# A change to a kernel

A Trainium2 kernel in raw Bass. Each change is traced through the code before it is run; then its result is given, and at the end why.

## The inputs

From the reference program:

~~~python
kernel_name = 'mk_adaln_d2_jaxref_r8_0e26ff'
~~~

The reference program's inputs, by name, type and shape:

~~~text
L0_attn_x: float32 [4, 1024, 128]
L0_attn_W_in: float32 [128, 512]
L0_attn_b_in: float32 [512]
L0_attn_conv_w: float32 [256, 1, 4]
L0_attn_conv_b: float32 [256]
L0_attn_A: float32 [256, 16]
L0_attn_C: float32 [256, 16]
L0_attn_Dp: float32 [256]
L0_attn_W_out: float32 [256, 128]
L0_attn_b_out: float32 [128]
L0_ffn_w_ln1: float32 [128]
L0_ffn_Wq: float32 [128, 1024]
L0_ffn_Wkva: float32 [128, 48]
L0_ffn_Wkvb: float32 [16, 512]
L0_ffn_Wo: float32 [1024, 128]
L0_ffn_w_ln2: float32 [128]
L0_ffn_Wgate: float32 [128, 8]
L0_ffn_expert_bias: float32 [8]
L0_ffn_Wg: float32 [8, 128, 64]
L0_ffn_Wu: float32 [8, 128, 64]
L0_ffn_Wd: float32 [8, 64, 128]
L0_ffn_sWg: float32 [1, 128, 64]
L0_ffn_sWu: float32 [1, 128, 64]
L0_ffn_sWd: float32 [1, 64, 128]
L0_c: float32 [4, 128]
L0_wmod: float32 [128, 768]
L1_attn_Wd_q_w: float32 [128, 64]
L1_attn_Wd_q_b: float32 [64]
L1_attn_Wu_q_w: float32 [64, 128]
L1_attn_Wu_q_b: float32 [128]
L1_attn_Wq_r_w: float32 [64, 128]
L1_attn_Wq_r_b: float32 [128]
L1_attn_Wk_r_w: float32 [128, 128]
L1_attn_Wk_r_b: float32 [128]
L1_attn_Wd_kv_w: float32 [128, 64]
L1_attn_Wd_kv_b: float32 [64]
L1_attn_Wu_k_w: float32 [64, 128]
L1_attn_Wu_k_b: float32 [128]
L1_attn_Wu_v_w: float32 [64, 128]
L1_attn_Wu_v_b: float32 [128]
L1_attn_Wo_w: float32 [128, 128]
L1_attn_Wo_b: float32 [128]
L1_ffn_Wr: float32 [128, 8]
L1_ffn_W1: float32 [8, 128, 512]
L1_ffn_b1: float32 [8, 512]
L1_ffn_W2: float32 [8, 512, 128]
L1_ffn_b2: float32 [8, 128]
L1_ffn_fw1: float32 [128, 512]
L1_ffn_fb1: float32 [512]
L1_ffn_fw2: float32 [512, 128]
L1_ffn_fb2: float32 [128]
L1_c: float32 [4, 128]
L1_wmod: float32 [128, 768]
~~~

## The kernel

This version passes the check below. Parts that the changes do not touch are left out, as marked.

~~~python
import numpy as np
from contextlib import ExitStack, contextmanager
import concourse.bass as bass
from concourse import mybir
F32 = mybir.dt.float32
BF16 = mybir.dt.bfloat16
ALU = mybir.AluOpType
ACT = mybir.ActivationFunctionType
AX = mybir.AxisListType
B, T, D = 4, 1024, 128
N = B * T
E = 256
# ... lines 13 to 15 left out
NG = H // HG
CH = 512
# ... lines 18 to 28 left out
def batch(b, c=None):
    return slice(b * T, (b + 1) * T) if c is None else slice(b * T + c * CH, b * T + (c + 1) * CH)
# ... lines 31 to 33 left out
        ctx.sems = []
# ... lines 35 to 40 left out
def semaphore(nc, ctx, name):
    ctx.sems.append(nc.alloc_semaphore(name))
    return ctx.sems[-1]
def setup(nc, S, A):
    with stage(nc) as ctx:
# ... lines 46 to 50 left out
        ps = ctx.enter_context(nc.psum_tensor("ps_mod", [D, 2, 6, B], F32))
        loaded = semaphore(nc, ctx, "loaded")
        silu_done = semaphore(nc, ctx, "silu_done")
        mod_ready = semaphore(nc, ctx, "mod_ready")
        chain = semaphore(nc, ctx, "setup_chain")
        block = ctx.enter_context(nc.Block())
        @block.sync
        def _(sp):
            sp.dma_start(cT[:, 0, :], A["c0T"]).then_inc(loaded, 16)
            sp.dma_start(cT[:, 1, :], A["c1T"]).then_inc(loaded, 16)
            sp.dma_start(wm[:, 0, :], A["wmod0"]).then_inc(loaded, 16)
# ... lines 62 to 74 stand in the diff
        def _(pe):
            pe.wait_ge(silu_done, 1)
            for l in range(2):
                for j in range(6):
                    last = pe.matmul(ps[:, l, j, :], wm[:, l, j * D:(j + 1) * D], cs[:, l, :], start=True, stop=True)
            last.then_inc(mod_ready, 1)
        @block.vector
        def _(dve):
            n = 0
            def link(ins):
# ... lines 85 to 90 left out
            dve.tensor_copy(S.ident_bf[:, :], S.ident[:, :])
            dve.wait_ge(mod_ready, 1)
            link(dve.tensor_copy(S.mod[:, :, :, :], ps[:, :, :, :]))
            for l in range(2):
                for j in (1, 4):
                    link(dve.tensor_scalar_add(S.mod[:, l, j, :], S.mod[:, l, j, :], 1.0))
                for j in (2, 5):
                    g = S.mod[:, l, j, :]
                    link(dve.tensor_scalar(sign[:, :], g, 0.0, 2.0, ALU.is_ge, ALU.mult))
                    link(dve.tensor_scalar_add(sign[:, :], sign[:, :], -1.0))
# ... lines 101 to 118 stand in the diff
        mean, centered, squared, variance, deviation, inverted, spread, scaled, shifted = sems
        block = ctx.enter_context(nc.Block())
        @block.tensor
        def _(pe):
            for b in range(B):
                for c in range(2):
                    last = pe.matmul(ps[:, batch(b, c)], S.mean[:, :], S.xT[:, batch(b, c)], start=True, stop=True)
# ... lines 126 to 145 stand in the diff
                               bias=S.mod[:, l, shift, b:b + 1]).then_inc(shifted, 1)
        @block.vector
        def _(dve):
            for b in range(B):
                dve.wait_ge(mean, b + 1)
                dve.tensor_tensor(xc[:, batch(b)], S.xT[:, batch(b)], ps[:, batch(b)], ALU.subtract).then_inc(centered, 1)
            dve.wait_ge(deviation, 1)
            dve.reciprocal(rows[:, :], rows[:, :]).then_inc(inverted, 1)
            for b in range(B):
                dve.wait_ge(spread, b + 1)
                dve.scalar_tensor_tensor(out=S.hT[:, batch(b)], in0=xc[:, batch(b)], scalar=S.mod[:, l, scale, b:b + 1],
                                         in1=ps[:, batch(b)], op0=ALU.mult, op1=ALU.mult).then_inc(scaled, 1)
# ... lines 158 to 164 stand in the diff
        block = ctx.enter_context(nc.Block())
        @block.scalar
# ... lines 167 to 185 stand in the diff
            dve.reciprocal(rows[:, :], rows[:, :]).then_inc(inverted, 1)
            for b in range(B):
                dve.wait_ge(spread, b + 1)
                dve.scalar_tensor_tensor(out=dst[:, batch(b)], in0=src[:, batch(b)], scalar=S.vec(weight),
                                         in1=ps[:, batch(b)], op0=ALU.mult, op1=ALU.mult)
def recurrent(nc, S, A):
    PAD = 3
    with ExitStack() as outer:
        xconv = outer.enter_context(nc.sbuf_tensor("xconv", [128, 2, N], F32))
        sz = outer.enter_context(nc.sbuf_tensor("sz", [128, 2, N], F32))
# ... lines 196 to 198 left out
        hs = outer.enter_context(nc.sbuf_tensor("hs", [128, 1 + T], F32))
        with stage(nc) as ctx:
            W_in = ctx.enter_context(nc.sbuf_tensor("W_in", [D, 4 * 128], F32))
            xp = ctx.enter_context(nc.sbuf_tensor("xp", [128, 2, B, PAD + T], F32))
            ps = ctx.enter_context(nc.psum_tensor("ps_in", [128, 2, 2, T], F32))
            loaded = semaphore(nc, ctx, "ssm_loaded")
# ... lines 205 to 207 left out
            evacuated = semaphore(nc, ctx, "ssm_evacuated")
# ... lines 209 to 227 left out
            def _(pe):
                pe.wait_ge(in_loaded, 16)
                for r in range(2 * B):
# ... lines 231 to 233 left out
                    for m in range(2):
                        w = W_in[:, (2 * kind + m) * 128:(2 * kind + m + 1) * 128]
                        for c in range(2):
                            last = pe.matmul(ps[:, r % 2, m, c * CH:(c + 1) * CH], w, S.hT[:, batch(b, c)],
# ... lines 238 to 240 left out
            def _(act):
                act.wait_ge(padded, 1)
                for r in range(2 * B):
                    b, kind = r // 2, r % 2
                    act.wait_ge(projected, r + 1)
                    for m in range(2):
                        to = sz[:, m, batch(b)] if kind else xp[:, m, b, PAD:PAD + T]
                        act.activation(to, ps[:, r % 2, m, :], ACT.Sigmoid if kind else ACT.Identity,
                                       bias=S.vec("b_in", 2 * kind + m)).then_inc(evacuated, 1)
            @block.vector
            def _(dve):
                n = 0
                for b in range(B):
                    dve.wait_ge(evacuated, 4 * b + 2)
                    for k in range(PAD, -1, -1):
                        for m in range(2):
                            x, w, acc = xp[:, m, b, k:k + T], S.vec("conv_w", 4 * m + k), xconv[:, m, batch(b)]
# ... lines 258 to 264 left out
        with stage(nc) as ctx:
            ROUNDS, TOLERANCE, STEPS = 8, 1e-5, 64
# ... lines 267 to 271 left out
            driven, stepped = semaphore(nc, ctx, "ssm_driven"), semaphore(nc, ctx, "ssm_stepped")
# ... lines 273 to 277 left out
            def _(pe):
                for c in range(2):
                    for b in range(B):
                        for m in range(2):
                            last = pe.matmul(u[32 * b:32 * b + 32, c * CH:(c + 1) * CH], A_sb[:, m, :],
                                             xconv[:, m, batch(b, c)], start=(m == 0), stop=(m == 1))
# ... lines 284 to 311 left out
            def _(act):
# ... lines 313 to 319 left out
                with act.If(act.value_load(failed[0:1, 0:1], min_val=0, max_val=1) > 0):
                    act.sem_inc(stepped, 1)
                    with act.Fori(0, T // STEPS) as i:
                        for j in range(STEPS):
                            act.wait_ge(stepped, i * STEPS + (j + 1))
                            act.activation(hs[:, bass.ds(i * STEPS + (j + 1), 1)], u[:, bass.ds(i * STEPS + j, 1)], ACT.Tanh,
                                           bias=hs[:, bass.ds(i * STEPS + j, 1)]).then_inc(stepped, 1)
                act.drain()
        with stage(nc) as ctx:
            ps_y = ctx.enter_context(nc.psum_tensor("ps_y", [128, 2, T], F32))
# ... lines 330 to 357 left out
            def _(act):
                for b in range(B):
# ... lines 360 to 362 left out
                    act.activation(o[:, b % 2, :], ps_o[:, b % 2, :], ACT.Identity, bias=S.vec("b_out")).then_inc(biased, 1)
            @block.vector
            def _(dve):
                for b in range(B + 1):
# ... lines 367 to 375 left out
                    if b >= 1:
                        p = b - 1
                        dve.wait_ge(biased, b)
                        dve.scalar_tensor_tensor(out=S.xT[:, batch(p)], in0=o[:, p % 2, :], scalar=S.mod[:, 0, 2, p:p + 1],
                                                 in1=S.xT[:, batch(p)], op0=ALU.mult, op1=ALU.add).then_inc(added, 1)
def latent_weights(nc, ctx, S, A):
    def sb(name, shape):
        return ctx.enter_context(nc.sbuf_tensor("l_" + name, shape, F32))
    W = S.latent = State()
# ... lines 385 to 387 left out
    W.loaded = semaphore(nc, ctx, "l_weights_loaded")
    W.count = 10
def load_latent_weights(sp, S, A):
    W = S.latent
    for to, x in ((W.WqnT, "Wq_nT"), (W.Wo, "Wo0")):
        sp.dma_start(to[:, :, :], A[x].rearrange("(g p) d -> p g d", p=128)).then_inc(W.loaded, 16)
    sp.dma_start(W.WkvbD[:, :, :], A["WkvbD"].rearrange("p (g d) -> p g d", g=NG)).then_inc(W.loaded, 16)
    for to, x in ((W.Wk, "WkA"), (W.Wl, "Wkv_l"), (W.cos, "cosP"), (W.sin, "sinP"), (W.one_row, "one_row"), (W.mask, "mask_wide")):
        sp.dma_start(to[:, :], A[x]).then_inc(W.loaded, 16)
# ... lines 397 to 402 left out
def latent_scores(nc, S, A, xn):
    R, M, KT, NGR = 16, 17, T // 128, B * NG
    NQ, NOB, NB, PR, LEAD, NFIRST = 3, 6, 3, 4, 8, 6
    STEPS = [(c, kt, max(c * CH, kt * 128), (c + 1) * CH - max(c * CH, kt * 128)) for c in range(2) for kt in range(4 * c + 4)]
# ... lines 407 to 440 left out
    tiles = 0
# ... lines 442 to 450 left out
    def emitted(n, i):
# ... lines 452 to 458 left out
        total, at = sum(cost(u) for u in units[lo:hi]), lo
# ... lines 460 to 468 left out
    with stage(nc) as ctx:
# ... lines 470 to 473 left out
        W = S.latent
        Wq, Wk, Wl, Wvo, cos, sin, one_row, mask = W.Wq, W.Wk, W.Wl, W.Wvo, W.cos, W.sin, W.one_row, W.mask
        Q = [sb(f"Q{i}", [128, 2, T]) for i in range(NQ)]
        Qh = [sb(f"Qh{i}", [128, 2, T], BF16) for i in range(2)]
        Ql = [sb(f"Ql{i}", [128, 2, T], BF16) for i in range(2)]
        K = [sb(f"K{i}", [128, T]) for i in range(2)]
# ... lines 480 to 492 left out
        ps_t = ctx.enter_context(nc.psum_tensor("l_ps_t", [128, NB, CH], F32))
# ... lines 494 to 540 left out
        def _(pe):
            def tile(k):
                return ps_t[:, k % NB, :]
            def emit(u):
# ... lines 545 to 549 left out
                if kind == "max":
# ... lines 551 to 556 left out
                    for x, (q, k) in enumerate(((Qh, Kh), (Qh, Kl), (Ql, Kh))):
                        for a in range(2):
                            rows = slice(64 * a, 64 * a + 64)
# ... lines 560 to 577 left out
                else:
                    _, n, p, c = unit
                    h = (n % NG) * HG + 2 * p
                    pe.matmul(tile(t), Wq[:, h:h + 2, :].rearrange("d h r -> d (h r)"),
                              xn[:, batch(n // NG, c)], start=True, stop=True).then_inc(tile_ready, 1)
# ... lines 583 to 589 left out
            def scores(n, i, p):
# ... lines 591 to 597 left out
                for a in range(2):
                    rows = slice(64 * a, 64 * a + 64)
# ... lines 600 to 649 left out
        def _(act):
            act.wait_ge(absorbed, 1)
            act.activation(Wq[:, :, 0:32], ps_st[0][:, 0, :].rearrange("d (h r) -> d h r", r=32), ACT.Identity).then_inc(absorb_kept, 1)
            act.activation(Wvo[:, :, :].rearrange("p g d -> p (g d)"), ps_st[0][:, 1, :], ACT.Identity).then_inc(absorb_kept, 1)
            def turned(n):
# ... lines 655 to 657 left out
                act.activation(m_row[n % 2][:, :], ps_st[turn_item(n) % 2][0:4 * KT, 0, 0:128], ACT.Identity).then_inc(consumed, 1)
            def keep(n, c):
# ... lines 660 to 662 left out
                act.activation(o[n % NOB][:, c * CH:(c + 1) * CH], ps_o[:, :], ACT.Identity).then_inc(o_kept, 1)
            def halve(u):
# ... lines 665 to 668 left out
                if units[u][0] == "k":
                    act.activation(Kh[x % 2][:, cols], K[x % 2][:, cols], ACT.Identity).then_inc(halved, 1)
                else:
                    act.activation(Qh[x % 2][:, units[u][2], cols], Q[x % NQ][:, units[u][2], cols], ACT.Identity).then_inc(halved, 1)
# ... lines 673 to 744 left out
        def _(dve):
# ... lines 746 to 750 left out
            def take(u):
# ... lines 752 to 754 left out
                if kind == "max":
                    _, n, qt, p, lo, w = unit
                    for a in range(2):
                        ps = ps_t[:, (t + a) % NB, 0:w]
                        to = m_half[:, lo // CH, a, p, qt:qt + 1]
                        dve.wait_ge(tile_ready, t + a + 1)
                        if lo + w == (qt + 1) * 128:
                            dve.tensor_tensor_reduce(out=masked[(t + a) % NB][:, 0:w], in0=ps, in1=mask[:, CH - w:CH], scale=-1.0, scalar=-NEG,
                                                     op0=ALU.add, op1=ALU.min, accum_out=to).then_inc(tile_freed, 1)
                        else:
                            dve.tensor_reduce(to, ps, AX.X, ALU.max, negate=True).then_inc(tile_freed, 1)
# ... lines 766 to 810 left out
def head_weights(nc, ctx, S, A):
    def sb(name, shape):
        return ctx.enter_context(nc.sbuf_tensor("h_" + name, shape, F32))
    W = S.head = State()
    W.Wd, W.bd, W.Wu, W.Wk, W.Wkv = sb("Wd", [D, 2, 64]), sb("bd", [128, 1]), sb("Wu", [64, 3, D]), sb("Wk", [D, 2, D]), sb("Wkv", [128, 2, D])
    W.Wo, W.bv, W.cos, W.sin = sb("Wo", [128, NG, D]), sb("bv", [128, NG]), sb("cos", [128, T]), sb("sin", [128, T])
    W.loaded = semaphore(nc, ctx, "h_weights_loaded")
    W.count = 15
def load_head_weights(sp, S, A):
    W = S.head
    for to, x in ((W.Wd[:, 0, :], "Wd_q"), (W.Wd[:, 1, :], "Wd_kv"), (W.bd[0:64, :], "bd_q"), (W.bd[64:128, :], "bd_kv"),
# ... lines 822 to 824 left out
        sp.dma_start(to, A[x]).then_inc(W.loaded, 16)
    sp.dma_start(W.Wo[:, :, :], A["WoG1"].rearrange("p (g d) -> p g d", g=NG)).then_inc(W.loaded, 16)
def head_attention(nc, S, A):
    M, KT, NGR, MP = 9, T // 128, B * NG, 3
# ... lines 829 to 832 left out
    NB, PR, NBUF, NOB, NLOAD, MIX = 3, 4, 4, 7, 12, 16
# ... lines 834 to 853 left out
    q1 = nc.dram_tensor("q1_parts", [B, 3, 128, T], BF16).ap()
    k1 = nc.dram_tensor("k1_parts", [B, 3, 128, T], BF16).ap()
    with stage(nc) as ctx:
# ... lines 857 to 860 left out
        W = S.head
# ... lines 862 to 865 left out
        Q = [sb(f"Q{i}", [128, 2, T], BF16) for i in range(NBUF)]
        K = [sb(f"K{i}", [128, 2, T], BF16) for i in range(NBUF)]
# ... lines 868 to 889 left out
        def mix(eng, b, u, done, base):
            a, t, w = a_[u], b_[u], u_[u]
            at = base + (1 - u) * (MIX // 2)
# ... lines 893 to 895 left out
            eng.wait_ge(done, at + 1)
            eng.tensor_tensor(a[:, :], a[:, :], w[:, :], ALU.add).then_inc(done, 1)
            eng.wait_ge(done, at + 3)
# ... lines 899 to 901 left out
            eng.wait_ge(done, at + 4)
            eng.tensor_copy(parts[u][:, 0, :], a[:, :]).then_inc(done, 1)
            eng.wait_ge(done, at + 5)
            eng.tensor_tensor(a[:, :], a[:, :], parts[u][:, 0, :], ALU.subtract).then_inc(done, 1)
            eng.wait_ge(done, at + 6)
            eng.tensor_copy(parts[u][:, 1, :], a[:, :]).then_inc(done, 1)
            eng.wait_ge(done, at + 7)
            eng.tensor_tensor(parts[u][:, 2, :], a[:, :], parts[u][:, 1, :], ALU.subtract).then_inc(done, 1)
        def load_part(eng, n, u):
            src, to = (q1, k1)[u][n // NG], (Q, K)[u][n % NBUF]
            for a in range(2):
                lo, row = 64 * a, (n % NG) * 32 + 16 * a
                rows = src[:, row:row + 16, :].rearrange("n (r p) t -> n r (p t)", p=2)
                for count in (3, 2, 1):
                    part = rows[0:count] if u else rows[3 - count].unsqueeze(0).broadcast_to([count, 8, 2 * T])
                    eng.dma_start(to[lo:lo + 8 * count, :, :].rearrange("x p t -> x (p t)"), part).then_inc(loads[n % NBUF], 16)
# ... lines 918 to 970 left out
        def _(pe):
# ... lines 972 to 975 left out
            def product(key):
                kind, b, x = key[0], key[1], item[key]
                to = free_slot(x)[:, :, :].rearrange("p a c -> p (a c)")
# ... lines 979 to 989 left out
                else:
# ... lines 991 to 994 left out
                    for c in range(2):
                        cols = slice(c * CH, (c + 1) * CH)
                        src = ct[0:64, cols] if kind[0] == "q" else ct[64:128, cols] if kind == "ku" else S.hT[:, batch(b, c)]
                        last = pe.matmul(to[:, cols], w, src, start=True, stop=True)
                last.then_inc(st_ready, 1)
            def maxima(n, u):
# ... lines 1001 to 1008 left out
                for a in range(2):
                    rows = slice(64 * a, 64 * a + D6)
                    pe.matmul(ps_max[:, (t + a) % NB, :], Q[n % NBUF][rows, p, qt * 128:(qt + 1) * 128],
                              K[n % NBUF][rows, p, lo:lo + CH], start=True, stop=True).then_inc(max_ready, 1)
            def turn(n):
                to = free_slot(item["turn", n])
# ... lines 1015 to 1017 left out
            def scores(n, i, p):
                c, kt = i // KT, i % KT
                to = free_slot(item["s", n, i, p])
                if i == 0 and p == 0:
                    pe.wait_ge(m_landed[n % 2], 16 * HG * (n // 2 + 1))
                for a in range(2):
                    rows = slice(64 * a, 64 * a + D6 + MP)
# ... lines 1025 to 1065 left out
        def _(act):
            def evict(key):
# ... lines 1068 to 1070 left out
                if kind == "ct":
                    act.activation(ct[:, :], ps, ACT.Identity, bias=bd[:, 0:1]).then_inc(consumed, 1)
                elif kind == "v":
                    act.activation(V[b % 2][:, :, :, 0:8], ps.rearrange("p (k h d) -> p k h d", h=H, d=8), ACT.Identity).then_inc(consumed, 1)
                elif kind == "out":
# ... lines 1076 to 1078 left out
                    act.activation(moved[:, cols], ps[:, 0:CH], ACT.Identity, bias=bo[:, b:b + 1], scale=S.mod[:, 1, 2, b:b + 1]).then_inc(consumed, 1)
                else:
# ... lines 1081 to 1084 left out
                    to = {"a": a_, "b": b_, "u": u_}[kind[1]]["qk".index(kind[0])]
                    bias = {"qa": "Wq_r_b", "qb": "Wq_r_bs", "qu": "Wu_q_b", "ka": "Wk_r_b", "kb": "Wk_r_bs", "ku": "Wu_k_b"}[kind]
                    act.activation(to[:, :], ps, ACT.Identity, bias=S.vec(bias)).then_inc(consumed, 1)
            def turned(n):
# ... lines 1089 to 1091 left out
                act.activation(m_row[n % 2][:, :], ps_st[item["turn", n] % 2][0:HG * MP * KT, 0, 0:64].bitcast(BF16), ACT.Identity)\
                   .then_inc(consumed, 1)
            def keep(n, c):
# ... lines 1095 to 1097 left out
                act.activation(o[n % NOB][:, c * CH:(c + 1) * CH], ps_o[:, :], ACT.Identity).then_inc(o_kept, 1)
# ... lines 1099 to 1127 left out
        def _(pool):
# ... lines 1129 to 1141 left out
            def join(b):
                for c in range(2):
                    pool.wait_ge(consumed, item["out", b, c] + 1)
                    pool.tensor_tensor(S.xT[:, batch(b, c)], S.xT[:, batch(b, c)], moved[:, c * CH:(c + 1) * CH], ALU.add)\
# ... lines 1146 to 1195 left out
CAP = 320
NT = N // 128
X = 8
def route(nc, S, A, src, comb):
    name = "r0_"
    with stage(nc) as ctx:
# ... lines 1202 to 1205 left out
        Wg, bias, number = sb("W", [D, X]), sb("bias", [128, X]), sb("number", [128, X])
        logits, work = sb("logits", [128, NT, X]), sb("work", [128, NT, X])
        hot = [sb(f"hot{i}", [128, NT, X]) for i in range(2)]
        top = [sb(f"top{i}", [128, NT]) for i in range(2)]
        low, e2, w = sb("low", [128, NT]), sb("e2", [128, NT]), sb("w", [128, 2, NT])
        weights, rest = sb("weights", [128, NT, X]), sb("rest", [128, NT, X])
        parts = sb("parts", [128, NT, 3, X], BF16)
        ps = ctx.enter_context(nc.psum_tensor(name + "ps", [128, NT, X], F32))
        ps_t = ctx.enter_context(nc.psum_tensor(name + "ps_t", [3 * X, 2, T // 2], F32))
        loaded, made, chain, diff, exped, weighed, turned, kept = [
            sem(x) for x in ("loaded", "made", "chain", "diff", "exped", "weighed", "turned", "kept")]
# ... lines 1217 to 1219 left out
        def _(sp):
            sp.dma_start(Wg[:, :], A["Wgate"]).then_inc(loaded, 16)
            sp.dma_start(number[:, :], A["number"].partition_broadcast(128)).then_inc(loaded, 16)
            sp.dma_start(bias[:, :], A["gate_b"].partition_broadcast(128)).then_inc(loaded, 16)
            load_gated_weights(sp, S, A)
        @block.gpsimd
        def _(pool):
            pool.memset(S.gated.Wg[:, X // 2, 64:128], 0.0).then_inc(S.gated.padded, 1)
            pool.memset(S.gated.Wu[:, X // 2, 64:128], 0.0).then_inc(S.gated.padded, 1)
            pool.wait_ge(S.gated.padded, 2)
            pool.memset(S.gated.Wd[64:128, X // 2, :], 0.0).then_inc(S.gated.padded, 1)
        @block.tensor
# ... lines 1232 to 1238 stand in the diff
                if q >= 2:
                    pe.wait_ge(kept, q - 1)
                for t in range(8):
                    last = pe.transpose(ps_t[:, q % 2, t * 64:(t + 1) * 64].bitcast(BF16), parts[:, q * 8 + t, :, :].rearrange("p n x -> p (n x)"), S.ident_bf[:, :])
                last.then_inc(turned, 1)
        @block.scalar
        def _(act):
            act.wait_ge(diff, 1)
# ... lines 1247 to 1254 stand in the diff
            def link(ins):
                nonlocal n
                n += 1
                ins.then_inc(chain, 1)
                dve.wait_ge(chain, n)
            def over(x):
                return x.unsqueeze(2).broadcast_to([128, NT, X])
            def every(x):
                return x.unsqueeze(1).broadcast_to([128, NT, X])
            dve.wait_ge(loaded, 16 * NLOAD)
            dve.wait_ge(made, 1)
            link(dve.tensor_tensor(logits[:, :, :], ps[:, :, :], every(bias[:, :]), ALU.add))
# ... lines 1267 to 1289 left out
def gated_weights(nc, ctx, S):
# ... lines 1291 to 1293 left out
    W = S.gated = State()
    W.Wg, W.Wu, W.Wd = sb("Wg", [D, NP, 128]), sb("Wu", [D, NP, 128]), sb("Wd", [128, NP, D])
    W.pick = sb("pick", [3 * X, NP - 1, 128])
    W.loaded, W.padded = semaphore(nc, ctx, "g_loaded"), semaphore(nc, ctx, "g_padded")
def load_gated_weights(sp, S, A):
    W, NP = S.gated, X // 2 + 1
    for to, x in ((W.Wg, "Wg"), (W.Wu, "Wu")):
        sp.dma_start(to[:, 0:NP - 1, :].rearrange("p n (a i) -> p (n a) i", a=2), A[x].rearrange("e d i -> d e i")).then_inc(W.loaded, 16)
    sp.dma_start(W.Wd[:, 0:NP - 1, :], A["Wd"].rearrange("(n a) i d -> (a i) n d", a=2)).then_inc(W.loaded, 16)
    for to, x in ((W.Wg[:, NP - 1, 0:64], "sWg"), (W.Wu[:, NP - 1, 0:64], "sWu"), (W.Wd[0:64, NP - 1, :], "sWd")):
        sp.dma_start(to, A[x][0]).then_inc(W.loaded, 16)
    sp.dma_start(W.pick[:, :, :], A["pick_e"].rearrange("e (n p) -> e n p", p=128)).then_inc(W.loaded, 16)
def gated_experts(nc, S, A, xn, comb):
    NC = N // CH
    NP = X // 2 + 1
    W = S.gated
    with stage(nc) as ctx:
# ... lines 1311 to 1319 left out
        cast, up_done, gated, multiplied, made, summed, kept, joined = [
            sem(x) for x in ("cast", "up", "gated", "multiplied", "made", "summed", "kept", "joined")]
# ... lines 1322 to 1330 left out
        def _(pe):
            def up(c, p):
# ... lines 1333 to 1335 left out
                pe.matmul(ps_g[x % 2][:, :], W.Wg[:, p, :], xn[:, cols], start=True, stop=True)
                last = pe.matmul(ps_u[x % 2][:, :], W.Wu[:, p, :], xn[:, cols], start=True, stop=True)
                if p < NP - 1:
                    last = pe.matmul(ps_w[x % 2][:, :], pick[:, p, :], comb[:, cols], start=True, stop=True)
# ... lines 1340 to 1366 left out
        def _(dve):
            def join(c):
                cols, gain = slice(c * CH, (c + 1) * CH), S.mod[:, 0, 5, c // 2:c // 2 + 1]
                dve.scalar_tensor_tensor(out=S.xT[:, cols], in0=S.hT[:, cols], scalar=gain, in1=S.xT[:, cols], op0=ALU.mult, op1=ALU.add).then_inc(kept, 1)
                dve.wait_ge(kept, c + 1)
                dve.wait_ge(summed, (c + 1) * NP)
                dve.scalar_tensor_tensor(out=S.xT[:, cols], in0=ps_o[c % 2][:, :], scalar=gain, in1=S.xT[:, cols], op0=ALU.mult, op1=ALU.add)\
# ... lines 1374 to 1389 left out
def row_scratch(nc, ctx, S):
    S.y_rows = nc.dram_tensor("y_rows", [2 * N + X * CAP, D], F32).ap()
    S.zero = ctx.enter_context(nc.sbuf_tensor("zero", [128, T], F32))
    S.rows_cleared, S.zero_set = semaphore(nc, ctx, "rows_cleared"), semaphore(nc, ctx, "zero_set")
    S.rows_count = 2 * N // T
# ... lines 1395 to 1398 left out
def capacity_experts(nc, S, A):
    R, F, NC, KN = X + 1, 4, N // CH, 2 * NT
# ... lines 1401 to 1409 left out
    x_rows = nc.dram_tensor("x_rows", [N, D], F32).ap()
    f_mask = nc.dram_tensor("f_mask", [1, N], BF16).ap()
    with stage(nc) as ctx:
# ... lines 1413 to 1423 left out
        ones = sb("ones", [128, NT])
        rows = sb("rows", [128, NT * D])
        G = rows[:, 0:ST * D].rearrange("p (j d) -> p j d", d=D)
        XT = rows[:, ST * D:ST * D + 10 * 128]
# ... lines 1428 to 1447 left out
        ps_y, ps_t = [psum(f"ps_y{i}") for i in range(2)], [psum(f"ps_t{i}") for i in range(2)]
        loaded, fb_loaded, experts_loaded, set_, rows_turned, rows_kept, rows_stored = [
            sem(x) for x in ("loaded", "fb_loaded", "experts_loaded", "set", "rows_turned", "rows_kept", "rows_stored")]
# ... lines 1451 to 1458 left out
        def _(sp):
# ... lines 1460 to 1464 left out
            for q in range(NT // 4):
                sp.wait_ge(rows_kept, q + 1)
                sp.dma_start(x_rows.rearrange("(p t) d -> p (t d)", p=128)[:, q * CH:(q + 1) * CH], rows[:, q * CH:(q + 1) * CH]).then_inc(rows_stored, 16)
# ... lines 1468 to 1479 left out
            for c in range(NC):
                sp.wait_ge(joined, c + 1)
                sp.dma_start(A["out"][:, c * CH:(c + 1) * CH], S.xT[:, c * CH:(c + 1) * CH]).then_inc(stored, 16)
            sp.wait_ge(stored, 16 * NC)
        @block.tensor
        def _(pe):
# ... lines 1486 to 1494 left out
            def up(k, half):
# ... lines 1496 to 1498 left out
                if kind == "fb":
                    src, n, e = S.hT[:, x * CH:(x + 1) * CH], CH, X
                else:
# ... lines 1502 to 1504 left out
                    src, n, e = XT[:, lo:lo + CAP], CAP, x
# ... lines 1506 to 1533 left out
            def limit_of(e):
                pe.wait_ge(elig_ready, e + 1)
                pe.matmul(ps_t[1][:, e:e + 1], behind, count[:, e, NT - 1:NT], start=True, stop=True).then_inc(limited, 1)
# ... lines 1537 to 1563 left out
            pe.wait_ge(rows_kept, NT // 4)
# ... lines 1565 to 1617 left out
        def _(act):
            def keep_rows(q):
                act.wait_ge(rows_turned, q + 1)
                act.activation(rows[:, q * CH:(q + 1) * CH], ps_t[q % 2][:, :], ACT.Identity).then_inc(rows_kept, 1)
            def bend(k):
# ... lines 1623 to 1626 left out
                for half in range(2):
                    act.wait_ge(up_done, 2 * k + half + 1)
                    for f in range(2):
                        i = 2 * half + f
                        bias = S.vec("fb1", i) if kind == "fb" else S.vec("b1", 4 * x + i)
                        act.activation(hidden[k % 2][:, i, 0:n], ps_h[half][:, f, 0:n], ACT.Gelu, bias=bias).then_inc(gelu, 1)
            def keep_fb(c):
# ... lines 1634 to 1637 left out
                act.activation(y_fb[c % NEARLY][:, :], ps_y[k % 2][:, :], ACT.Identity, bias=fbg[:, b:b + 1], scale=S.mod[:, 1, 5, b:b + 1]).then_inc(fb_kept, 1)
# ... lines 1639 to 1653 left out
        def _(pool):
            pool.memset(ones[:, :], 1.0).then_inc(set_, 1)
            pool.wait_ge(rows_stored, 16 * (NT // 4))
# ... lines 1657 to 1668 left out
        def _(dve):
# ... lines 1670 to 1675 left out
            def over_x(a):
                return a.unsqueeze(2).broadcast_to([128, NT, X])
            def per_t(a):
                return a.unsqueeze(1).broadcast_to([128, NT, X])
# ... lines 1680 to 1686 left out
            link(dve.tensor_copy(logits[:, :, :], ps_y[0][:, 0:NT * X].rearrange("p (t x) -> p t x", x=X)))
# ... lines 1688 to 1700 left out
            for e in range(X):
                link(dve.tensor_tensor(elig[:, e, :], work[:, :, e], notfb[:, :], ALU.mult))
                dve.tensor_tensor_scan(count[:, e, :], ones[:, :], elig[:, e, :], start, ALU.mult, ALU.add).then_inc(elig_ready, 1)
                dve.wait_ge(limited, e + 1)
                link(dve.scalar_tensor_tensor(out=over[:, e, :], in0=count[:, e, :], scalar=ps_t[1][:, e:e + 1], in1=elig[:, e, :],
# ... lines 1706 to 1708 left out
            link(dve.tensor_tensor(base[:, :], first, ps_t[1][:, 0:X], ALU.subtract))
            link(dve.tensor_tensor(slot[:, :, :], count[:, :, :], base[:, :].unsqueeze(2).broadcast_to([128, X, NT]), ALU.add))
            link(dve.tensor_tensor(over[:, :, :], elig[:, :, :], over[:, :, :], ALU.subtract))
            link(dve.tensor_tensor(over[:, :, :], over[:, :, :], notfb[:, :].unsqueeze(1).broadcast_to([128, X, NT]), ALU.mult))
# ... lines 1713 to 1739 left out
            link(dve.tensor_copy(inv[:, :, :].rearrange("p v j -> p (v j)"), ps_t[0][:, 0:NV * ST]))
            link(dve.scalar_tensor_tensor(out=d[:, :], in0=inv[:, 0, :], scalar=float(NT), in1=inv[:, 1, :], op0=ALU.mult, op1=ALU.add))
            link(dve.tensor_scalar(big[:, :], d[:, :], float(N), float(N), ALU.is_gt, ALU.mult))
# ... lines 1743 to 1748 left out
            def keep_x(e):
# ... lines 1750 to 1753 left out
                dve.tensor_copy(XT[:, lo:lo + 128 * len(TILES[e])], ps_t[e % 2][:, 0:128 * len(TILES[e])]).then_inc(x_kept, 1)
# ... lines 1755 to 1765 left out
            def add_fb(c):
# ... lines 1767 to 1771 left out
                dve.tensor_tensor(S.xT[:, c * CH:(c + 1) * CH], S.xT[:, c * CH:(c + 1) * CH], masked[:, :], ALU.add).then_inc(fb_added, 1)
# ... lines 1773 to 1784 left out
            for c in range(NC):
                dve.wait_ge(summed, c + 1)
                cols = slice(c * CH, (c + 1) * CH)
                dve.wait_ge(fb_added, NC)
                dve.scalar_tensor_tensor(out=S.xT[:, cols], in0=ps_t[c % 2][:, :], scalar=S.mod[:, 1, 5, c // 2:c // 2 + 1], in1=S.xT[:, cols],
                                         op0=ALU.mult, op1=ALU.add).then_inc(joined, 1)
def program(nc, A):
    S = State()
    with ExitStack() as ctx:
        S.xT = ctx.enter_context(nc.sbuf_tensor("xT_sb", [D, N], F32))
        S.hT = ctx.enter_context(nc.sbuf_tensor("hT", [D, N], F32))
# ... lines 1796 to 1803 stand in the diff
        with nc.Block() as block:
            @block.gpsimd
            def _(pool):
                pool.memset(S.eps[:, :], LN_EPS)
        with stage(nc) as early:
            latent_weights(nc, early, S, A)
            setup(nc, S, A)
            layernorm(nc, S, 0, 0)
            recurrent(nc, S, A)
            layernorm(nc, S, 0, 1)
            latent_attention(nc, S, A)
        with stage(nc) as late:
            row_scratch(nc, late, S)
            with stage(nc) as middle:
                head_weights(nc, middle, S, A)
                with stage(nc) as half:
                    gated_weights(nc, half, S)
                    xn = half.enter_context(nc.sbuf_tensor("xn_moe", [D, N], F32))
                    comb = half.enter_context(nc.sbuf_tensor("comb0", [3 * X, N], BF16))
                    rmsnorm(nc, S, S.hT, xn, "ln2", "rms2")
                    route(nc, S, A, xn, comb)
                    gated_experts(nc, S, A, xn, comb)
# ... lines 1826 to 1829 left out
def layout(i):
# ... lines 1831 to 1836 left out
    def beside(*a):
        return np.concatenate(a, axis=-1).astype(np.float32)
# ... lines 1839 to 1851 left out
    a = {
        "xT": i["L0_attn_x"].reshape(N, D).T, "c0T": i["L0_c"].T, "c1T": i["L1_c"].T,
        "wmod0": i["L0_wmod"], "wmod1": i["L1_wmod"],
        "vecs": np.concatenate([v[n] for n in VEC], axis=1),
        "W_in": i["L0_attn_W_in"], "A": i["L0_attn_A"], "CT": i["L0_attn_C"].T, "W_out": i["L0_attn_W_out"],
        "Wq_nT": grouped(Wq, 0, 32).T, "Wq_r": grouped(Wq, 32, 64),
        "Wkv_l": Wkva[:, 0:16], "WkA": np.tile(beside(np.zeros((D, 1)), Wkva[:, 0:16], np.zeros((D, 15)), Wkva[:, 16:48]), (1, 2)),
        "WkvbD": np.stack([np.concatenate([beside(np.zeros((32, 32 * j + 1)), i["L0_ffn_Wkvb"][:, (g * HG + j) * 32:(g * HG + j + 1) * 32].T,
                                                  np.zeros((32, 111 - 32 * j))) for j in range(HG)]) for g in range(NG)], axis=1).reshape(128, NG * D),
        "Wo0": i["L0_ffn_Wo"].reshape(H, 64, D)[:, 0:32].reshape(H * 32, D),
        "Wgate": i["L0_ffn_Wgate"], "gate_b": i["L0_ffn_expert_bias"].reshape(1, 8),
        "Wg": i["L0_ffn_Wg"], "Wu": i["L0_ffn_Wu"], "Wd": i["L0_ffn_Wd"],
# ... lines 1864 to 1867 left out
        "Wu_k": paired(i["L1_attn_Wu_k_w"]), "Wu_v": i["L1_attn_Wu_v_w"], "bvG": beside(i["L1_attn_Wu_v_b"].reshape(NG, HG, 8), np.zeros((NG, HG, 24))).reshape(NG, 128).T,
        "WoG1": beside(i["L1_attn_Wo_w"].reshape(NG, HG, 8 * D), np.zeros((NG, HG, 24 * D))).reshape(NG, 128, D).transpose(1, 0, 2).reshape(128, NG * D), "Wr": i["L1_ffn_Wr"], "b2": i["L1_ffn_b2"].reshape(1, X * D), "W1": i["L1_ffn_W1"], "W2": i["L1_ffn_W2"],
        "fw1": i["L1_ffn_fw1"], "fw2": i["L1_ffn_fw2"],
    }
    a = {n: np.ascontiguousarray(x) for n, x in a.items()}
    a.update(constants())
    return a
def constants():
    t = np.arange(T, dtype=np.float32)
    f0 = (1.0 / np.float32(100000.0) ** (np.arange(0, 32, 2, dtype=np.float32) / np.float32(32))).astype(np.float32)
    a0 = np.outer(t, f0).astype(np.float32)
    f1 = (np.float32(10000.0) ** (np.float32(-2.0) * np.arange(64, dtype=np.float32)) / np.float32(64)).astype(np.float32)
    a1 = (t[:, None] * f1[None, :]).astype(np.float32)
    sign = np.tile(np.array([-1.0, 1.0], np.float32), 64)[:, None]
    def paired(a):
        return a.reshape(NG, 2, 2, 8, -1).transpose(0, 2, 3, 1, 4).reshape(a.shape)
    def rows(x):
        x = np.repeat(x.T, 2, axis=0)
        return np.tile(x, (128 // x.shape[0], 1)).astype(np.float32)
    q = np.arange(128)
    c = {
                "pick_e": (np.arange(X * 64)[None, :] // 64 == np.arange(3 * X)[:, None] % X),
        "number": np.arange(X)[None, :],
        "dispatch": np.concatenate([np.tile(np.concatenate([np.arange(X), np.arange(X) * CAP + CAP]), (128, 1)), -1.0 * (q[:, None] < q[None, :]),
# ... lines 1892 to 1899 stand in the diff
        "cos1": paired(rows(np.cos(a1))), "sin1": paired(rows(np.sin(a1)) * sign),
        "mask_wide": np.where((np.arange(CH)[None, :] - (CH - 128)) <= q[:, None], 0.0, NEG).astype(np.float32),
    }
    return {n: np.ascontiguousarray(x, dtype=np.float32) for n, x in c.items()}
def kernel(**inputs):
    from concourse import bacc
    from concourse.bass_utils import run_bass_kernel_spmd
    nc = bacc.Bacc("TRN2", target_bir_lowering=False, num_devices=1)
    arrays, A = {}, {}
    for name, a in layout(inputs).items():
        arrays["in_" + name] = a
        A[name] = nc.dram_tensor("in_" + name, a.shape, mybir.dt.from_np(a.dtype), kind="ExternalInput").ap()
    A["out"] = nc.dram_tensor("out_xT", (D, N), F32, kind="ExternalOutput").ap()
    program(nc, A)
    r = run_bass_kernel_spmd(nc, [arrays], core_ids=[0])
    return np.asarray(r.results[0]["out_xT"]).T.reshape(B, T, D)
~~~

## The check

Each version is built for the chip and then run in the instruction-level simulator with its race detector on. The run must end, and the outputs must be finite and agree with the reference within bounds. A version can fail by a data race, a semaphore race, a deadlock, NaN or inf, wrong values, a read of memory that it has not written, or a refusal by the build. The simulator fills memory that was never written with NaN and refuses most reads of bytes that still belong to an earlier tile.

## Change 1, to the kernel above

~~~diff
--- before.py
+++ after.py
@@ -62,13 +62,13 @@
             sp.dma_start(wm[:, 1, :], A["wmod1"]).then_inc(loaded, 16)
             sp.dma_start(S.vecs[:, :], A["vecs"]).then_inc(loaded, 16)
             sp.dma_start(S.ident[:, :], A["ident"]).then_inc(loaded, 16)
-            sp.dma_start(S.mean_sel[:, :, :], A["mean_sel"].rearrange("p (h q) -> p h q", h=2)).then_inc(loaded, 16)
-            sp.dma_start(S.spread[:, :, :], A["spread"].rearrange("p (h q) -> p h q", h=2)).then_inc(loaded, 16)
-            for b in range(B):
-                sp.dma_start(S.xT[:, batch(b)], A["xT"][:, batch(b)]).then_inc(loaded, 16)
+            sp.dma_start(S.mean_sel[:, :, :], A["mean_sel"].rearrange("p (h q) -> p h q", h=8)).then_inc(loaded, 16)
+            sp.dma_start(S.spread[:, :, :], A["spread"].rearrange("p (h q) -> p h q", h=8)).then_inc(loaded, 16)
             sp.wait_ge(loaded, 192)
         @block.scalar
         def _(act):
+            for b in range(B):
+                act.dma_start(S.xT[:, batch(b)], A["xT"][:, batch(b)]).then_inc(loaded, 16)
             act.wait_ge(loaded, 192)
             act.activation(cs[:, :, :], cT[:, :, :], ACT.Silu).then_inc(silu_done, 1)
         @block.tensor
@@ -101,18 +101,25 @@
                     link(dve.scalar_tensor_tensor(out=mag[:, :], in0=g, scalar=-1.0, in1=g, op0=ALU.mult, op1=ALU.max))
                     link(dve.tensor_scalar_max(mag[:, :], mag[:, :], 0.25))
                     link(dve.tensor_tensor(g, mag[:, :], sign[:, :], ALU.mult))
-def mean_rows(pe, S, ps, sq, b, c):
-    h, q = b // 2, 2 * (b % 2) + c
-    return pe.matmul(ps[32 * q:32 * q + 32, 0:CH], S.mean_sel[:, h, :], sq[:, batch(b, c)], start=(h == 0), stop=(h == 1))
-def spread_row(pe, S, ps, rows, h, q):
-    j = 4 * h + q
-    return pe.matmul(ps[:, j * CH:(j + 1) * CH], S.spread[32 * q:32 * q + 32, h, :], rows[32 * q:32 * q + 32, :], start=True, stop=True)
+def mean_rows(pe, S, ps, sq, b):
+    for k in range(4):
+        for c in range(2):
+            h, q = 4 * (b // 2) + k, 2 * (b % 2) + c
+            at = b * T + c * CH + k * 128
+            last = pe.matmul(ps[32 * q:32 * q + 32, 0:128], S.mean_sel[:, h, :], sq[:, at:at + 128], start=(h == 0), stop=(h == 2 * B - 1))
+    return last
+def spread_rows(pe, S, ps, rows, pair):
+    for k in range(4):
+        for q in range(4):
+            h, at = 4 * pair + k, pair * 2 * T + q * CH + k * 128
+            last = pe.matmul(ps[:, at:at + 128], S.spread[32 * q:32 * q + 32, h, :], rows[32 * q:32 * q + 32, :], start=True, stop=True)
+    return last
 def layernorm(nc, S, l, kind):
     shift, scale = 3 * kind, 3 * kind + 1
     with stage(nc) as ctx:
         xc = ctx.enter_context(nc.sbuf_tensor(f"xc{l}{kind}", [D, N], F32))
         sq = ctx.enter_context(nc.sbuf_tensor(f"sq{l}{kind}", [D, N], F32))
-        rows = ctx.enter_context(nc.sbuf_tensor(f"rows{l}{kind}", [D, CH], F32))
+        rows = ctx.enter_context(nc.sbuf_tensor(f"rows{l}{kind}", [D, 128], F32))
         ps = ctx.enter_context(nc.psum_tensor(f"ps_ln{l}{kind}", [D, N], F32))
         sems = [semaphore(nc, ctx, f"ln{l}{kind}_{x}") for x in
                 ("mean", "centered", "squared", "variance", "deviation", "inverted", "spread", "scaled", "shifted")]
@@ -126,20 +133,17 @@
                 last.then_inc(mean, 1)
             for b in range(B):
                 pe.wait_ge(squared, b + 1)
-                mean_rows(pe, S, ps, sq, b, 0).then_inc(variance, 1)
-                mean_rows(pe, S, ps, sq, b, 1).then_inc(variance, 1)
+                mean_rows(pe, S, ps, sq, b).then_inc(variance, 1)
             pe.wait_ge(inverted, 1)
-            for h in range(2):
-                for q in range(4):
-                    last = spread_row(pe, S, ps, rows, h, q)
-                last.then_inc(spread, 2)
+            for pair in range(2):
+                spread_rows(pe, S, ps, rows, pair).then_inc(spread, 2)
         @block.scalar
         def _(act):
             for b in range(B):
                 act.wait_ge(centered, b + 1)
                 act.activation(sq[:, batch(b)], xc[:, batch(b)], ACT.Square).then_inc(squared, 1)
-            act.wait_ge(variance, 2 * B)
-            act.activation(rows[:, :], ps[:, 0:CH], ACT.Sqrt, bias=S.eps[:, 0:1]).then_inc(deviation, 1)
+            act.wait_ge(variance, B)
+            act.activation(rows[:, :], ps[:, 0:128], ACT.Sqrt, bias=S.eps[:, 0:1]).then_inc(deviation, 1)
             for b in range(B):
                 act.wait_ge(scaled, b + 1)
                 act.activation(S.hT[:, batch(b)], S.hT[:, batch(b)], ACT.Identity,
@@ -158,7 +162,7 @@
 def rmsnorm(nc, S, src, dst, weight, name):
     with stage(nc) as ctx:
         sq = ctx.enter_context(nc.sbuf_tensor(f"sq_{name}", [D, N], F32))
-        rows = ctx.enter_context(nc.sbuf_tensor(f"rows_{name}", [D, CH], F32))
+        rows = ctx.enter_context(nc.sbuf_tensor(f"rows_{name}", [D, 128], F32))
         ps = ctx.enter_context(nc.psum_tensor(f"ps_{name}", [D, N], F32))
         squared, meansq, root, inverted, spread = [semaphore(nc, ctx, f"{name}_{x}") for x in
                                            ("squared", "meansq", "root", "inverted", "spread")]
@@ -167,19 +171,16 @@
         def _(act):
             for b in range(B):
                 act.activation(sq[:, batch(b)], src[:, batch(b)], ACT.Square).then_inc(squared, 1)
-            act.wait_ge(meansq, 2 * B)
-            act.activation(rows[:, :], ps[:, 0:CH], ACT.Sqrt, bias=S.eps[:, 0:1]).then_inc(root, 1)
+            act.wait_ge(meansq, B)
+            act.activation(rows[:, :], ps[:, 0:128], ACT.Sqrt, bias=S.eps[:, 0:1]).then_inc(root, 1)
         @block.tensor
         def _(pe):
             for b in range(B):
                 pe.wait_ge(squared, b + 1)
-                mean_rows(pe, S, ps, sq, b, 0).then_inc(meansq, 1)
-                mean_rows(pe, S, ps, sq, b, 1).then_inc(meansq, 1)
+                mean_rows(pe, S, ps, sq, b).then_inc(meansq, 1)
             pe.wait_ge(inverted, 1)
-            for h in range(2):
-                for q in range(4):
-                    last = spread_row(pe, S, ps, rows, h, q)
-                last.then_inc(spread, 2)
+            for pair in range(2):
+                spread_rows(pe, S, ps, rows, pair).then_inc(spread, 2)
         @block.vector
         def _(dve):
             dve.wait_ge(root, 1)
@@ -1232,7 +1233,7 @@
         def _(pe):
             pe.wait_ge(loaded, 16 * NLOAD)
             for t in range(NT):
-                last = pe.matmul(ps[:, t, :], src[:, t:N:NT], Wg[:, :], start=True, stop=True)
+                last = pe.matmul(ps[:, t, :], src[:, t * 128:(t + 1) * 128], Wg[:, :], start=True, stop=True)
             last.then_inc(made, 1)
             pe.wait_ge(weighed, 1)
             for q in range(B):
@@ -1247,8 +1248,7 @@
             act.activation(e2[:, :], e2[:, :], ACT.Exp).then_inc(exped, 1)
             for q in range(B):
                 act.wait_ge(turned, q + 1)
-                to = comb[:, :].rearrange("r (p t) -> r t p", t=NT)[:, q * 8:(q + 1) * 8, :]
-                act.activation(to, ps_t[:, q % 2, :].bitcast(BF16).rearrange("r (t p) -> r t p", p=128), ACT.Identity).then_inc(kept, 1)
+                act.activation(comb[:, batch(q)], ps_t[:, q % 2, :].bitcast(BF16), ACT.Identity).then_inc(kept, 1)
         @block.vector
         def _(dve):
             n = 0
@@ -1796,8 +1796,8 @@
         S.vecs = ctx.enter_context(nc.sbuf_tensor("vecs_sb", [D, NVEC], F32))
         S.mod = ctx.enter_context(nc.sbuf_tensor("mod", [D, 2, 6, B], F32))
         S.mean = ctx.enter_context(nc.sbuf_tensor("mean_mat", [D, D], F32))
-        S.mean_sel = ctx.enter_context(nc.sbuf_tensor("mean_sel_sb", [D, 2, 32], F32))
-        S.spread = ctx.enter_context(nc.sbuf_tensor("spread_sb", [D, 2, D], F32))
+        S.mean_sel = ctx.enter_context(nc.sbuf_tensor("mean_sel_sb", [D, 8, 32], F32))
+        S.spread = ctx.enter_context(nc.sbuf_tensor("spread_sb", [D, 8, D], F32))
         S.ident = ctx.enter_context(nc.sbuf_tensor("ident_sb", [D, D], F32))
         S.ident_bf = ctx.enter_context(nc.sbuf_tensor("ident_bf", [D, D], BF16))
         S.eps = ctx.enter_context(nc.sbuf_tensor("eps", [D, 1], F32))
@@ -1892,8 +1892,8 @@
                                     np.tile(np.arange(128), (128, 1)), np.repeat(q[:, None] + 128 * np.arange(2)[None, :], N // 128, axis=1),
                                     np.tile(np.arange(N // 128) + 1, (128, 2)),
                                     2 * N + 1 + np.arange(X * CAP).reshape(-1, 128).T, np.where(q[:, None] == 0, -CAP, 0)], axis=1),
-        "mean_sel": (np.arange(64)[None, :] % 32 == np.arange(64)[None, :] // 32) / np.float32(D) * np.ones((D, 1)),
-        "spread": (np.arange(256)[None, :] // 128 == q[:, None] % 32),
+        "mean_sel": (np.arange(256)[None, :] % 32 == np.arange(256)[None, :] // 32) / np.float32(D) * np.ones((D, 1)),
+        "spread": (np.arange(1024)[None, :] // 128 == q[:, None] % 32),
         "ident": np.eye(128, dtype=np.float32),
         "cosP": np.where(q[:, None] % 64 < 32, 1.0, rows(np.cos(a0))), "sinP": np.where(q[:, None] % 64 < 32, 0.0, rows(np.sin(a0)) * sign),
         "one_row": (q[:, None] % 64 == 0),
~~~

### Trace

**Step 1. The hunks in order.**
- Setup, sync and scalar: `mean_sel` and `spread` are loaded with h=8. The four `S.xT` loads move from `sp` to `act`, still incrementing `loaded`.
- `mean_rows`/`spread_rows`: 128-column chunks and h in 0..7. They touch PSUM bank 0 for the means, all 8 banks for the spread, and `rows` of [D,128].
- `layernorm`: `variance` gets one increment per b, and `spread` gets 2 per pair.
- `rmsnorm`: the same, with `meansq`.
- `route`, tensor: contiguous token tiles into `ps[:, t, :]`.
- `route`, scalar: the copy goes to `comb[:, batch(q)]`.
- Allocations: `mean_sel_sb` [D,8,32] and `spread_sb` [D,8,D].
- Constants: 256 and 1024 columns.

**Step 2. The count of `loaded`.** The loads on `sp` are cT x2, wm x2, vecs, ident, mean_sel and spread, so 8. With 4 on `act` that makes 12, and 12*16 = 192. Both `sp.wait_ge(loaded, 192)` and `act.wait_ge(loaded, 192)` ask for the full sum. Could two queues sharing the semaphore let a wait pass early? DMAs of different queues finish in any order, but 192 cannot be reached until every one of the 12 has posted its whole 16. The Trainium skill's DMA page says only the full count means all data landed, and this wait is for the full count. The vector block's wait is in the left-out lines 85 to 90; `loaded` keeps its total.

**Step 3. Can `act` issue before it waits?** The four `act.dma_start` calls precede the `act` wait in program order, so no cycle forms. An ACT-issued plain fp32 copy is legal HWDGE. Source and destination slices are both [128,1024]. The first printed reader of `S.xT` is PE in `layernorm`, a later stage. Within setup, `act` cannot reach its Silu and `sp` cannot finish before the data lands.

**Step 4. Shapes of the constants.** `mean_sel` is (1,256)/128 times ones (128,1), giving [128,256]; with h=8, q=32, which matches [D,8,32]. Column i is nonzero where i%32 == i//32, so block h has 1/128 in column h only. `spread` is (1,1024)//128 compared with q%32, giving [128,1024]; with h=8, q=128. Block h is one on partitions with p%32 == h.

**Step 5. `mean_rows` by hand.** For b=0, k=0: c=0 gives h=0, q=0, at=0, start; c=1 gives h=0, q=1, at=512, start. For k=3: h=3, at=384 and 896, no flags. For b=1 the quadrants are 2 and 3, with h=0 starting at 1024 and 1536. For b=2, k=0: h=4, q=0, at=2048, accumulating. For b=3, k=3, c=1: h=7, q=3, at=3968, stop, ending at column 4096 = N. Each quadrant gets h=0..7 once, one start and one stop.

Does a start in one quadrant erase another open group in bank 0? Outputs are exactly 32 partitions. By the Trainium skill's PSUM page, the zero region is the bank times the written quadrants, so quadrant 2's start leaves quadrants 0 and 1 alone. Inside one quadrant all eight matmuls name the same columns 0:128, and each adds zero to the rows other than h. Row 32q+h receives the mean square of its own chunk. Rows h=8..31 are written as zero.

**Step 6. Bank 0 against the centring reads.** In `layernorm`, bank 0 first holds the mean for batch 0. `mean_rows` for b=0 waits `squared` >= 1, which follows `centered` >= 1, the DVE read of banks 0 and 1. Later DVE reads are of banks 2 to 7, while PE writes only bank 0. No conflict appears.

**Step 7. The root.** `mean_rows` returns k=3, c=1 and is incremented once per b, so `variance` ends at 4 and `act.wait_ge(variance, B)` needs 4. PE matmuls complete in order, so the last one covers the earlier seven. The Sqrt reads `ps[:, 0:128]`, all 128 partitions written, into `rows` [D,128]. Unused rows are sqrt(eps), and their reciprocal is finite. `rows[:, :]` in DVE has the new width. In `rmsnorm`, `meansq` also ends at 4 against `B`.

**Step 8. `spread_rows` by hand.** pair=0, k=0: q=0..3 gives at=0, 512, 1024, 1536, banks 0 to 3. k=1 gives 128, 640, 1152, 1664. pair=1, k=3, q=3: h=7, at=2048+1536+384=3968. The forward mapping is b*T+c*CH+k*128; with b=2*pair+b%2 and q=2*(b%2)+c this equals pair*2048+q*512+k*128. The chunks return to their own tokens.

Row tiles now alternate quickly: do two of them share a bank? The bank is 4*pair+q, so row tile q alone writes it within a pair, and pair 1 uses banks 4 to 7. That closes the collision between row tiles. Repeated starts in one bank clear bits, not the data already written, and nothing accumulates afterwards.

**Step 9. `spread` counts.** After pair 0 it is 2, and DVE takes b=0 and 1 from banks 0 to 3 while PE may write banks 4 to 7. After pair 1 it is 4, for b=2 and 3. The first overwrite of bank 0 waits `inverted`, which follows `root`/`deviation`, so the ACT read is done.

**Step 10. `route`.** Tile t now puts token t*128+p on partition p. `src[:, t*128:(t+1)*128]` is [128,128] and ends at 4096 for t=31. The PE transposes put tile q*8+t at bf16 columns t*128 of `ps_t[:, q % 2, :]`, 512 fp32 words = 1024 bf16. The new ACT copy is [24,1024] into `comb[:, q*1024:(q+1)*1024]`, so column (q*8+t)*128+p is the token again. Bias and number are broadcast over tokens. The middle of the routing chain is left out; its printed shapes treat t as a plain index. `kept` still rises once per q. `gated_experts` reads `comb[:, cols]` in token order.

**Step 11. Space.** Persistent growth is 768 B + 3072 B = 3840 B per partition; `rows` shrinks by 1536 B in the norm stages. The total for the fullest stage cannot be formed from the printed allocations. Other uses of the removed helper names could only stand in left-out lines.

**Step 12. Weighing.** No fault follows from the printed lines. The riskiest new access is the quick alternation of four row tiles writing PSUM in `spread_rows`; `at = pair * 2 * T + q * CH + k * 128` gives each row tile its own bank. Next comes the shared `loaded`, closed by the full wait for 192. The residual risk is the unseen SBUF total. The forecast is a pass.

Verdict before the run: it passes the check (chance of passing: 84 in 100).

### Result

The version passed the check. It also gave the right result on a Trainium2 chip.

## Why change 1 passed

A near version failed with a data race:

~~~text
PsumBankConflict: PSUM bank conflict (core 0): PE WRITE(ps_ln00) and the earlier PE WRITE(ps_ln00) both use PSUM bank 0, partitions 0-31, and nothing orders them: the earlier instruction is PE instruction #53 and engine PE is only synchronized with PE instructions through #52. PSUM collision: two Tensor Engine matmuls from different row tiles (stationary operands at SBUF partitions 0 and 32, tiling mode 32x128) write the same PSUM bank quadrant (partitions 0-127 and 0-127) without ordering. The PE array runs different row tiles of one tiling mode concurrently; on trn2 this is NRT error 1004 (PSUM_COLLISION) at 4 or more fp32 columns per matmul and silently wrong sums at 1-2 columns.
[cut]
~~~

From that version to this one:

~~~diff
--- before.py
+++ after.py
@@ -103,14 +103,15 @@
                     link(dve.tensor_tensor(g, mag[:, :], sign[:, :], ALU.mult))
 def mean_rows(pe, S, ps, sq, b):
-    for h in (2 * b, 2 * b + 1):
+    for k in range(4):
+        for c in range(2):
+            h, q = 4 * (b // 2) + k, 2 * (b % 2) + c
+            at = b * T + c * CH + k * 128
+            last = pe.matmul(ps[32 * q:32 * q + 32, 0:128], S.mean_sel[:, h, :], sq[:, at:at + 128], start=(h == 0), stop=(h == 2 * B - 1))
+    return last
+def spread_rows(pe, S, ps, rows, pair):
+    for k in range(4):
         for q in range(4):
-            last = pe.matmul(ps[32 * q:32 * q + 32, 0:128], S.mean_sel[:, h, :], sq[:, (4 * h + q) * 128:(4 * h + q + 1) * 128],
-                             start=(h == 0), stop=(h == 2 * B - 1))
-    return last
-def spread_rows(pe, S, ps, rows, b):
-    for h in (2 * b, 2 * b + 1):
-        for q in range(4):
-            last = pe.matmul(ps[:, (4 * h + q) * 128:(4 * h + q + 1) * 128], S.spread[32 * q:32 * q + 32, h, :], rows[32 * q:32 * q + 32, :],
-                             start=True, stop=True)
+            h, at = 4 * pair + k, pair * 2 * T + q * CH + k * 128
+            last = pe.matmul(ps[:, at:at + 128], S.spread[32 * q:32 * q + 32, h, :], rows[32 * q:32 * q + 32, :], start=True, stop=True)
     return last
 def layernorm(nc, S, l, kind):
@@ -135,6 +136,6 @@
                 mean_rows(pe, S, ps, sq, b).then_inc(variance, 1)
             pe.wait_ge(inverted, 1)
-            for b in range(B):
-                spread_rows(pe, S, ps, rows, b).then_inc(spread, 1)
+            for pair in range(2):
+                spread_rows(pe, S, ps, rows, pair).then_inc(spread, 2)
         @block.scalar
         def _(act):
@@ -179,6 +180,6 @@
                 mean_rows(pe, S, ps, sq, b).then_inc(meansq, 1)
             pe.wait_ge(inverted, 1)
-            for b in range(B):
-                spread_rows(pe, S, ps, rows, b).then_inc(spread, 1)
+            for pair in range(2):
+                spread_rows(pe, S, ps, rows, pair).then_inc(spread, 2)
         @block.vector
         def _(dve):
~~~

The riskiest place is `spread_rows`. Its stationary operand `S.spread[32 * q:32 * q + 32, h, :]` sits in row tile q, so four row tiles follow each other with no wait between. The rule, from the PSUM skill page and the message, is that two row tiles of one tiling mode must not write one PSUM bank quadrant unordered.

The line that keeps it is `h, at = 4 * pair + k, pair * 2 * T + q * CH + k * 128`. A bank holds CH = 512 fp32 columns, so row tile q writes only bank 4*pair + q: for pair 0, q=0 to 3 start at columns 0, 512, 1024, 1536 at k=0, and 128, 640, 1152, 1664 at k=1. Repeats in a bank come from the same row tile.

The near version wrote `ps[:, (4 * h + q) * 128:(4 * h + q + 1) * 128]`, which is bank h for every q. At h=0, q=0 wrote columns 0 to 127 and q=1 columns 128 to 255 of bank 0, from partitions 0 and 32. The message names exactly these stationary partitions, bank 0 of `ps_ln00`, and PE #53 as the earlier write. Disjoint columns do not help.

`mean_rows` has no such risk, since its stationary operand spans all 128 partitions. `then_inc(spread, 2)` per pair fits, because banks 0 to 3 together hold batches 0 and 1. The chip run also gave the right result.

The trace in hindsight. The forecast was right. Step 8 decided it: it asked whether two row tiles share a bank and closed this with bank 4*pair+q, the difference from the near version. Recounted: 12 loads give 192, the last column start is 3968, and growth is 768 + 3072 = 3840 B. Steps 2, 10 and 11 left the vector wait on `loaded`, the middle of the routing and the SBUF total to unprinted lines; the pass leaves no failure there in this version.

To carry over. When a change splits matmuls whose stationary operands start at different 32-partition rows into narrower column pieces, compute each output's bank by hand and check that unordered row tiles of one tiling mode never meet in one bank quadrant, even at disjoint columns.
